# A change to a kernel

A Trainium2 kernel in raw Bass. Each change is traced through the code before it is run; then its result is given, and at the end why.

## The inputs

From the reference program:

~~~python
kernel_name = 'mk_conv_attn_hybrid_d4_conv_nhwc128_r4_fb3479'
~~~

The reference program's inputs, by name, type and shape:

~~~text
x: float32 [4, 16, 16, 32]
L0_conv_w_qkv: float32 [32, 96]
L0_conv_b_qkv: float32 [96]
L0_conv_w_dw: float32 [96, 1, 3, 3]
L0_conv_b_dw: float32 [96]
L0_conv_pconv_off_w: float32 [4, 8, 8, 3, 3]
L0_conv_w_off: float32 [4, 18, 32]
L0_conv_b_off: float32 [4, 18]
L0_conv_pconv_mask_w: float32 [8, 8, 3, 3]
L0_conv_w_mask: float32 [9, 32]
L0_conv_b_mask: float32 [9]
L0_conv_w_proj: float32 [32, 32]
L0_conv_b_proj: float32 [32]
L1_conv_reduction_kernel: float32 [32, 4]
L1_conv_attention_kernel: float32 [4, 4]
L1_conv_conv_kernels: float32 [4, 3, 3, 32, 32]
L1_conv_bias: float32 [4, 32]
L1_conv_bn_scale: float32 [32]
L1_conv_bn_bias: float32 [32]
L1_conv_bn_mean: float32 [32]
L1_conv_bn_var: float32 [32]
L2_attn_Wq: float32 [32, 32]
L2_attn_Wk: float32 [32, 32]
L2_attn_Wv: float32 [32, 32]
L2_ffn_router_w: float32 [32, 8]
L2_ffn_router_b: float32 [8]
L2_ffn_expert_w: float32 [8, 32, 32]
L2_ffn_expert_b: float32 [8, 32]
L3_attn_mask: bool [4, 1024]
L3_attn_wq_w: float32 [512, 32]
L3_attn_wq_b: float32 [512]
L3_attn_wk_w: float32 [512, 32]
L3_attn_wk_b: float32 [512]
L3_attn_wv_w: float32 [512, 32]
L3_attn_wv_b: float32 [512]
L3_attn_dense_w: float32 [32, 512]
L3_attn_dense_b: float32 [32]
L3_ffn_sigma: float32 [16]
L3_ffn_phi: float32 [1024, 16]
L3_ffn_M_u: float32 [4, 3, 32, 32]
L3_ffn_M_phi_plus: float32 [4, 16, 32, 32]
L3_ffn_M_phi_minus: float32 [4, 16, 32, 32]
L3_ffn_log_weights: float32 [4]
L3_ffn_gumbel: float32 [4]
~~~

## The kernel

This version passes the check below. Parts that the changes do not touch are left out, as marked.

~~~python
from contextlib import ExitStack
import concourse.bass as bass
from concourse import mybir
F32 = mybir.dt.float32
BF16 = mybir.dt.bfloat16
ALU = mybir.AluOpType
ACT = mybir.ActivationFunctionType
AX = mybir.AxisListType
P = 128
B, H, W, C = 4, 16, 16, 32
N = H * W
NH = N // P
T = B * NH
G, HC, K2 = 4, 8, 9
TAPS = 5
J = G * K2
NOFF = J * 2 + K2
KV = 2 * HC
SLOT = 4 * KV
HP, WP = H + 2, W + 2
E = 8
NHEAD, D = 16, 32
HG = NHEAD * D // P
NF = 16
KU = 3
NSC = 4
STU = 2 * NF * D + KU * D
DH = NHEAD * D
HCOLS = 2 * D + 2
ROUND = 1.5 * 2.0 ** 23
BANK = 512
CST = (("ident", P), ("bmask", B), ("base", NH * 2 * J), ("boff", NOFF), ("pidx", 2), ("cs", 2 * NH),
# ... lines 33 to 35 left out
FRONT = (("wqkv", 3 * P), ("wdw", 27), ("bqkv", 3), ("bdw", 3), ("select", P), ("bmask8", B))
AROUND = (0, 1, 2, 3, 5, 6, 7, 8)
PWK = 5 * HC + C
# ... lines 39 to 42 left out
XT = P + 1
LAGS = P + XT
PARITY = 2 * 3 * (P // 2)
TURN = (("cs_out", N), ("expand", NHEAD * D))
NPART = 3 * NHEAD
MQ, QK, LQ, SQ = (E * C + E) // 4, 2 * DH // 4, 3 * DH // 4, STU // 4
def width(block):
    return sum(n for _, n in block)
def columns(tensor, block):
    out, at = {}, 0
    for name, n in block:
        out[name] = tensor[:, at:at + n]
        at += n
    return out
class Steps:
    def __init__(self, semaphore, names):
        self.sem, self.names, self.said = semaphore, names.split(), 0
        assert len(set(self.names)) == len(self.names)
    def __getitem__(self, name):
        return self.names.index(name) + 1
    def step(self, name):
        assert self.names[self.said] == name, (self.names[self.said], name)
        self.said += 1
        return 1
def hybrid(nc, x_ch, cst_d, front_d, pw_d, l1_d, attk_d, l2_d, moe_d, moeb_d, l3w_d, l3b_d, l3_d, turn_d, sigma_d, stu_d, toep_d, parity_d, out, DBG=()):
    with ExitStack() as ctx:
        def sb(name, shape, dt=F32):
            return ctx.enter_context(nc.sbuf_tensor(name, shape, dt))
        def sem(name):
            return ctx.enter_context(nc.semaphore(name))
# ... lines 73 to 113 left out
        w4 = sb("w4", [P, T * J * 4])
# ... lines 115 to 120 left out
        arena = sb("arena", [P, 15296])
# ... lines 122 to 124 left out
        pexp = sb("pexp", [P, J])
        psum_ = sb("psum_", [P, T * G])
        pinv = sb("pinv", [P, T * G])
        w4p = sb("w4p", [P, 2 * J * 4])
# ... lines 129 to 192 left out
        linw_d = nc.dram_tensor("lin_split", (3, C + 1, 3 * DH), BF16).ap()
        moew_d = nc.dram_tensor("moe_split", (3, C + 1, E * C + E), BF16).ap()
        stuw_d = nc.dram_tensor("stu_split", (3, C, STU), BF16).ap()
# ... lines 196 to 215 left out
        rows_d = nc.dram_tensor("index_rows", (T * J, P), BF16).ap()
        ps = ctx.enter_context(nc.psum_tensor("ps", [P, 8, BANK], F32))
        d_x, d_cst, d_front, d_pw, d_l1, d_l2, d_moe, d_l3, d_stu, d_toep, d_parity, d_late, d_out = (
            sem("loaded_" + n) for n in ("x", "cst", "front", "pw", "l1", "l2", "moe", "l3", "stu", "toep", "parity", "late", "out"))
        v0 = Steps(sem("vector_front"), "spare neg1 pos1 ahead identb npidx base stats moments eps xg "
                   + "qdiag " + " ".join(f"q{t}" for t in range(TAPS)) + " qsum k0 s20 s21 s30 s31 "
                   + " ".join(f"k{t}" for t in range(1, TAPS)) + " ksum"
                   + " pos gate clamp near0 near1 near index rest0 rest2 away hat0a low0 low2 hat0 rest1 rest3 gate1 sigmoid maskx"
                   + " low1 low3 hatm w4")
        a0 = Steps(sem("scalar_front"), "warm kdiag q k v comp s00 s01 s10 s11 qtok high0 high2 sigexp rows mid0 mid2 vconv"
                   " high1 high3 mid1 mid3 hat1a hat1")
# ... lines 227 to 231 left out
        d_rows = sem("index_rows_stored")
        d_den = sem("loaded_denominators")
        d_moe_out, d_lin_out, d_stu_out = (sem(n + "_split_stored") for n in ("moe", "lin", "stu"))
        d_moe_in, d_lin_in, d_stu_in = (sem(n + "_split_loaded") for n in ("moe", "lin", "stu"))
        d_ix = tuple(sem(f"index_loaded_{i}") for i in range(3))
        s_bc = sem("index_spread")
        s_bce = sem("index_copied")
        s_oh = sem("onehot_ready")
        s_gp = sem("samples_in_psum")
        s_ge = sem("samples_copied")
        s_pv = sem("values_product")
        s_px = sem("attention_exp")
        s_oa = sem("onehot_distance")
        s_os = sem("onehot_by_scalar")
        def unit_steps(u):
            names = []
            if u >= 2:
                names += [f"logit{u - 2}", f"peak{u - 2}"]
            if u >= 1:
                names += [f"keys{u - 1}"]
            if u >= 2:
                names += [f"w4p{u - 2}", f"part{u - 2}"]
            if u >= 1:
                names += [f"dots{u - 1}"]
            if u >= 3:
                names += [f"mixed{u - 3}"]
            if u >= 1:
                names += [f"wdots{u - 1}"]
            return names
        L = T - 1
        v1 = Steps(sem("vector_units"), " ".join(n for u in range(T) for n in unit_steps(u))
                   + f" logit{L - 1} peak{L - 1} keys{L} dots{L} w4p{L - 1} wdots{L} logit{L} peak{L} values{L - 1} mixed{L - 2} mixed{L - 1} w4p{L} values{L} mixed{L} inv att")
        t1 = Steps(sem("tensor_corner_sums"), f"corners{L - 2}")
        t2 = Steps(sem("tensor_conv"), "attT proj poolred katt conv x2T")
        a2 = Steps(sem("scalar_conv"), "attT poolred kexp y1")
        v2 = Steps(sem("vector_conv"), "x1 stats moments eps xpad pool poolbd kmax kneg kinv katt mix0 mix1 mix2 mix3"
                   " mixbd0 mixbd1 mixbd2 bmix bsum binv bcent bshift x2 x2t")
        LN = "sum cen sq var eps ln "
        v3 = Steps(sem("vector_attn"), LN + "kc score0 " + " ".join(f"score{b + 1} first{b} second{b} neg{b}" for b in range(B - 1))
# ... lines 271 to 281 left out
        a5 = Steps(sem("scalar_linear"), "pm0 pd0 s1a pm1 pd1 " + " ".join(f"ek{t} vc{t}" for t in range(T))
                   + " eq0 eq1 eq2 eq3 kv0 kv1 eq4 eq5 eq6 eq7 kv2 kv3")
        t5 = Steps(sem("tensor_linear"), "st0 k0 v0 k1 v1 st1 " + " ".join(f"k{t} v{t}" for t in range(2, T))
                   + " q0 q1 q2 q3 kv0 kv1 q4 q5 kv2 q6 q7 kv3 den dsum "
                   + "ex0 ex1 ex2 ex3 ex4 ex5 ex6 ex7 out0 fold0 out1 fold1")
# ... lines 287 to 292 left out
        a6 = Steps(sem("scalar_stu"), "pm0 pd0 s1a pm1 pd1 vp0 vp1 vp2 vp3 ar0 x5p0 vp4 vp5 vp6 vp7")
        t6 = Steps(sem("tensor_stu"), "st0 v0 v1 st1 " + " ".join(f"v{t}" for t in range(2, T)) + " out")
        block = ctx.enter_context(nc.Block())
        img = lambda ap: ap.rearrange("p (y x) -> p y x", y=H)
# ... lines 297 to 310 left out
        NV = T // 2
        tce = lambda ap: ap.rearrange("p (t c e) -> p t c e", e=E, c=C)
        def half_of(ap, q):
            return ap.rearrange("p (q n) -> p q n", q=2)[:, q, :]
        def parts_of(q):
            return half_of(parts, q).rearrange("p (t r c) -> p t r c", r=4, c=C)
        def stacked_half(q):
            return ps[:, 6 + q, :].bitcast(BF16)[:, 0:BANK]
        tiles4 = lambda ap: ap.rearrange("p (t c) -> p t c", c=C)
        def small(q):
            return ps[:, 6 + q, 0:KU * BANK // 4], ps[:, 6 + q, KU * BANK // 4:]
        TILES = [(r * B + b, r, b) for q in range(2) for r in range(2) for b in (2 * q, 2 * q + 1)]
        arp = ar_v.rearrange("p (i r q n) -> p i r q n", i=KU, r=2, q=2)
        x5pv = x5p.rearrange("p (r q n) -> p r q n", r=2, q=2)
        EB = (3, 4, 6, 7, 5, 0)
        psb = [ps[:, i, :].bitcast(BF16) for i in range(2)]
        image_and_pair = lambda i: (i // 4 * 2 + i % 2, i // 2 % 2)
        AR_BANK = 4
        S_BANK, M_BANK = 6, 7
# ... lines 330 to 335 left out
        QUARTERS = [(j, slice(j * C, (j + 1) * C)) for j in range(4)]
        BROWS = slice(2 * C, 2 * C + 3)
        GROUPS = tuple((at, min(8, J - at)) for at in range(0, J, 8))
        GRP = len(GROUPS)
        def rep(ap, n):
            return ap.unsqueeze(len(ap.shape)).broadcast_to(list(ap.shape) + [n])
        groups = lambda u: GRP * (u + 1)
        OWN = J // 4
        PARTS = 4
        index_parts = lambda u: PARTS * ((u + 2) // 3)
        SB = (2, 3, 4, 5)
        ROWS = T * J // 3
        turned_index = ps[:, 7, :].bitcast(BF16)[0:ROWS, 0:3 * P]
        KEYS = 4 * HC
        def table_part(i, part):
            if i % 2:
                return tabv[:, i // 2, part, :, KEYS:SLOT].rearrange("p s (d k) -> p s d k", k=4)
            return tabv[:, i // 2, part, :, 0:KEYS].rearrange("p s (k d) -> p s k d", k=4)
        def corners(i):
            return ps[:, TB[i], :].rearrange("p (k s d) -> p s d k" if i % 2 else "p (k s d) -> p s k d", k=4, s=B * G)
        def table_rest(i):
            return rest[:, i * BANK:(i + 1) * BANK].rearrange("p (s a c) -> p s a c", s=B * G, a=HC if i % 2 else 4)
        def samples(u, part):
            return gv[:, u // NH % 2, part, u % NH * J:(u % NH + 1) * J, :]
        def keys_product(engine, u):
            q = q_tok[:, u * C:(u + 1) * C].rearrange("p (g d) -> p g d", g=G)
            return engine.tensor_tensor(
                out=prod_k.rearrange("p (g n d) -> p g n d", g=G, d=HC),
                in0=samples(u, 0).rearrange("p (g s) (n d) -> p g (s n) d", g=G, d=HC),
                in1=q.unsqueeze(2).broadcast_to([P, G, 4 * K2, HC]), op=ALU.mult)
        def values_product(engine, u, groups=range(G)):
            w = half_of(w4p[:], u % 2).rearrange("p (g s n) -> p g s n", g=G, s=K2)
            for g in groups:
                ins = engine.tensor_tensor(
                    out=prod_v[u % 2].rearrange("p (g d s n) -> p g d s n", g=G, d=HC, s=K2)[:, g],
                    in0=samples(u, 1).rearrange("p (g s) (d n) -> p g d s n", g=G, n=4)[:, g],
                    in1=w[:, g].unsqueeze(1).broadcast_to([P, HC, K2, 4]), op=ALU.mult)
            return ins
        TB = (4, 5, 6, 3)
        IB = (0, 1, 2)
        def shifted_queries(copy, r, s):
            tap = AROUND[4 * s + r]
            dy, dx = tap // 3 - 1, tap % 3 - 1
            rows, at = slice(r * C, (r + 1) * C), (dy + 1) * W + dx + 1
            cols = slice(max(0, -dx), W - max(0, dx))
            return copy(q_st[rows, s, :, cols], img(ps[rows, 7, at:at + N])[:, :, cols])
        def heads_products(hg):
            return ps[:, 4 + hg, 0:B * HCOLS].rearrange("p (b n) -> p b n", b=B)
        @block.sync
        def _(sp):
            sp.dma_start(x[:], x_ch).then_inc(d_x, 16)
# ... lines 387 to 406 left out
            for u in range(1, T):
                for part in range(PARTS):
                    if u >= 2:
                        sp.wait_ge(s_gp, GRP * (u - 2) + part + 1)
                    js = slice(part * J // PARTS, (part + 1) * J // PARTS)
                    sp.dma_start(ixb[u % 3][:, js, :].rearrange("p j n -> p (j n)"),
                                 rows_d[u * J:(u + 1) * J, :][js].rearrange("j n -> (j n)").unsqueeze(0).broadcast_to([P, J // PARTS * P]))\
                        .then_inc(d_ix[u % 3], 16)
            def rows_first(ap):
                return ap.rearrange("t c n -> c t n")
# ... lines 417 to 429 left out
            for j, rows in QUARTERS:
# ... lines 431 to 435 left out
                sp.dma_start(rows_first(linw_d[:, C:C + 1, head]), lin3[one, :, LQ + QK:]).then_inc(d_lin_out, 16)
            sp.wait_ge(s_gp, groups(T - 1))
            sp.wait_ge(d_lin_out, 16 * 16)
            for k in range(3):
# ... lines 440 to 469 left out
            sp.wait_ge(d_out, 16)
        @block.gpsimd
        def _(pool_e):
            nc.gpsimd.memset(qkv_pad[:], 0.0).then_inc(g0.sem, g0.step("qkvpad"))
            nc.gpsimd.memset(q_flat[:], 0.0).then_inc(g0.sem, g0.step("qpad"))
            nc.gpsimd.memset(q_stack, 0.0).then_inc(g0.sem, g0.step("stackpad"))
            nc.gpsimd.memset(kv[:], 0.0).then_inc(g0.sem, g0.step("kvpad"))
            nc.gpsimd.memset(x1_pad[:], 0.0).then_inc(g0.sem, g0.step("xpad"))
            def power(out_ap, in_ap, exponent, name):
                nc.gpsimd.tensor_tensor(out=out_ap, in0=in_ap, in1=exponent, op=ALU.pow).then_inc(g0.sem, g0.step(name))
            pool_e.wait_ge(d_cst, 16)
            pool_e.wait_ge(v0.sem, v0["eps"])
            power(rstd[:, 0:1], var_eps[:, 0:1], c["neghalf"][:, 0:1], "rstd0")
            pool_e.wait_ge(d_front, 16)
            for t in range(K2):
                ins = nc.gpsimd.tensor_scalar(taps_v[:, t * P:(t + 1) * P], ident, f["wdw"][:, 2 * K2 + t:2 * K2 + t + 1],
                                              None, ALU.mult)
            ins.then_inc(g0.sem, g0.step("vdiag"))
            pool_e.wait_ge(d_l1, 32)
            nc.gpsimd.tensor_scalar(bn_var_eps[:], p1["bnvar"], 1e-5, None, ALU.add).then_inc(g0.sem, g0.step("bnvar"))
            pool_e.wait_ge(g0.sem, g0["bnvar"])
            power(bn_inv[:], bn_var_eps[:], c["neghalf"][:, 0:1], "bninv")
            pool_e.wait_ge(d_stu, 80)
            power(sig4[:], stu_sig[:], c["quarter"][:, 0:NF // 2], "sigma")
            nc.gpsimd.memset(fold2[:], 0.0).then_inc(g0.sem, g0.step("foldz"))
            pool_e.wait_ge(g0.sem, g0["foldz"])
            nc.gpsimd.tensor_copy(fold2[0:2 * D, 0:D], c["fold"][0:2 * D, :]).then_inc(g0.sem, g0.step("folda"))
            pool_e.wait_ge(g0.sem, g0["folda"])
            nc.gpsimd.tensor_copy(fold2[2 * D:P, D:2 * D], c["fold"][2 * D:P, :]).then_inc(g0.sem, g0.step("foldb"))
            pool_e.wait_ge(g0.sem, g0["foldb"])
            pool_e.wait_ge(v0.sem, v0["w4"])
            pool_e.wait_ge(a0.sem, a0["hat1"])
            for u in range(T - 2):
                pool_e.wait_ge(v1.sem, v1[f"part{u}"])
                values_product(nc.gpsimd, u, range(G - 1)).then_inc(s_pv, 1)
            pool_e.wait_ge(v2.sem, v2["eps"])
            power(rstd[:, 0:1], var_eps[:, 0:1], c["neghalf"][:, 0:1], "rstd1")
            pool_e.wait_ge(v3.sem, v3["eps"])
            pool_e.wait_ge(g0.sem, g0["rstd1"])
            power(rstd[:], var_eps[:], c["neghalf"], "rstd2")
            pool_e.wait_ge(t3.sem, t3["pv"])
            pool_e.wait_ge(g0.sem, g0["rstd2"])
            nc.gpsimd.memset(stack2[BROWS, :], 1.0).then_inc(g0.sem, g0.step("ones"))
            for name, v, before in (("rstd3", v4, (g0, "ones")), ("rstd4", v5, (g0, "gated")), ("rstd5", v6, (g0, "rstd41"))):
                for half in range(2):
                    cols = slice(half * T // 2, (half + 1) * T // 2)
                    pool_e.wait_ge(v.sem, v[f"eps{half}"])
                    pool_e.wait_ge(before[0].sem, before[0][before[1]])
                    power(rstd[:, cols], var_eps[:, cols], c["neghalf"][:, cols], f"{name}{half}")
                    before = (g0, f"{name}{half}")
                if v is v4:
                    pool_e.wait_ge(a4.sem, a4["experts"])
                    pool_e.wait_ge(v4.sem, v4["esel"])
                    nc.gpsimd.tensor_tensor(out=tce(gated[:, NV * E * C:]),
                                            in0=experts.rearrange("p (t e c) -> p t c e", e=E, c=C),
                                            in1=chosen[:].rearrange("p (t e) -> p t e", e=E)[:, NV:].unsqueeze(2)
                                            .broadcast_to([P, T - NV, C, E]), op=ALU.mult).then_inc(g0.sem, g0.step("gated"))
        @block.scalar
        def _(act):
            act.dma_start(cst[:], cst_d).then_inc(d_cst, 16)
            def copy(out_ap, in_ap, steps, name, scale=1.0):
                nc.scalar.activation(out_ap, in_ap, ACT.Copy, scale=scale).then_inc(steps.sem, steps.step(name))
# ... lines 532 to 561 left out
            def table_high(i):
                act.wait_ge(t0.sem, t0[f"table{i}"])
                copy(table_part(i, 0), corners(i), a0, f"high{i}")
            def table_mid(i):
                act.wait_ge(v0.sem, v0[f"rest{i}"])
                copy(table_part(i, 1), table_rest(i), a0, f"mid{i}")
# ... lines 568 to 573 left out
            def index_group(i):
                act.wait_ge(s_bc, i + 1)
                nc.scalar.activation(ixb[0][:, 4 * i:4 * i + 4, :].rearrange("p j n -> p (j n)"),
                                     ps[:, IB[i % 3], :], ACT.Copy).then_inc(s_bce, 1)
# ... lines 578 to 586 left out
            table_high(3)
            index_group(2)
            table_mid(1)
            table_mid(3)
            for i in range(3, 5):
                index_group(i)
            def sample_group(u, i):
                n, (at, count) = GRP * u + i, GROUPS[i]
                b, at = u // NH, u % NH * J + at
                act.wait_ge(s_gp, n + 1)
                if i == 0 and u >= 4:
                    act.wait_ge(s_pv, u - 3)
                nc.scalar.activation(gv[:, b % 2, :, at:at + count, :],
                                     ps[:, SB[n % len(SB)], 0:count * SLOT].rearrange("p (s a d) -> p a s d", s=count, a=2),
                                     ACT.Copy).then_inc(s_ge, 1)
            def unit_exp(u):
                act.wait_ge(v1.sem, v1[f"peak{u}"])
                at = (u % NH * B + u // NH) * G
                for g in range(G):
                    ins = nc.scalar.activation(pexp[:, g * K2:(g + 1) * K2], logit[:, g * K2:(g + 1) * K2], ACT.Exp,
                                               scale=-1.0, bias=peak[:, g:g + 1], accum_out=psum_[:, at + g:at + g + 1])
                ins.then_inc(s_px, 1)
            for i in range(5, 9):
                index_group(i)
            act.wait_ge(v0.sem, v0["away"])
            nc.scalar.activation(hat1, away, ACT.Abs, bias=neg1[:]).then_inc(a0.sem, a0.step("hat1a"))
            act.wait_ge(a0.sem, a0["hat1a"])
            nc.scalar.activation(hats.rearrange("p (n z) -> p n z", z=2)[:, :, 1], hat1, ACT.Relu,
                                 bias=pos1[:], scale=-1.0).then_inc(a0.sem, a0.step("hat1"))
            def split(parts, t, src, name, done_by):
                act.wait_ge(tw.sem, tw[done_by])
                copy(parts[:, t, :] if len(src.shape) == 2 else parts[:, t, :].rearrange("p (b n) -> p b n", b=2), src, aw, name)
            def weights_prepared(u):
                if u == 0:
                    act.wait_ge(d_l3, 9 * 16)
                    bias = lin_raw[:, LQ:LQ + QK]
                    nc.scalar.activation(bias, bias, ACT.Identity, bias=pos1[:]).then_inc(aw.sem, aw.step("bias"))
                    copy(nidentb[:], ident, aw, "nident", -1.0)
                    act.wait_ge(d_moe, 8 * 16)
                    copy(moe3[:, 0, :], moe_raw[:], aw, "mh")
                elif u == 3:
                    act.wait_ge(tw.sem, tw["wd3"])
                    copy(lin_raw[:].rearrange("p (b n) -> p b n", b=2)[:, :, QK:], dense_ps, aw, "wv")
                    act.wait_ge(aw.sem, aw["wv"])
                    copy(lin3[:, 0, :], lin_raw[:], aw, "lh")
                elif u == 5:
                    split(moe3, 1, moe_ps, "mm", "m1")
                elif u == 7:
                    split(moe3, 2, moe_ps, "ml", "m2")
            def distances(u):
                act.wait_ge(d_ix[u % 3], 16 * index_parts(u))
                if u >= 2:
                    act.wait_ge(s_gp, groups(u - 2))
                nc.scalar.activation(ohv[:, u % 2, 1, J - OWN:, :], ixb[u % 3][:, J - OWN:, :], ACT.Abs, bias=npidx[:])\
                    .then_inc(s_oa, 1)
            def own_one_hots(u):
                act.wait_ge(s_oa, u)
                nc.scalar.activation(ohv[:, u % 2, 1, J - OWN:, :], ohv[:, u % 2, 1, J - OWN:, :], ACT.Relu,
                                     bias=pos1[:], scale=-1.0).then_inc(s_os, 1)
# ... lines 646 to 661 left out
            act.wait_ge(t2.sem, t2["poolred"])
            nc.scalar.activation(pool_red[:].rearrange("p (b c) -> p b c", b=B), rep(ps[0:4, 2, 0:B], C), ACT.Relu).then_inc(a2.sem, a2.step("poolred"))
            act.wait_ge(vz.sem, vz["zneg"])
            nc.scalar.activation(soft[:], zsel[:], ACT.Exp, bias=zmax[:], accum_out=zsum[:])\
# ... lines 666 to 702 left out
            def middle(v, a, q):
                act.wait_ge(v.sem, v[f"pr{q}"])
                copy(parts_of(q)[:, :, 1, :], tiles4(half_of(lsq, q)), a, f"pm{q}")
                copy(parts_of(q)[:, :, 3, :], parts_of(q)[:, :, 0, :], a, f"pd{q}")
# ... lines 707 to 727 left out
            def heads_copied(hg):
                copy(mcv[:, hg].rearrange("p b s e -> p b (s e)"), heads_products(hg)[:, :, 0:2 * D], a5, f"kv{hg}")
# ... lines 730 to 753 left out
        def _(dve):
            nv = nc.vector
            def layernorm(src, v, pool_step):
                X = tok(src)
# ... lines 758 to 770 left out
            def less_mean(src, v, q):
                xq = tiles4(half_of(src, q))
                nv.reduce_sum(half_of(lsum[:], q), xq, axis=AX.X).then_inc(v.sem, v.step(f"sum{q}"))
                dve.wait_ge(v.sem, v[f"sum{q}"])
                nv.scalar_tensor_tensor(out=tiles4(half_of(lcen, q)), in0=rep(half_of(lsum[:], q), C), scalar=-1.0 / C,
                                        in1=xq, op0=ALU.mult, op1=ALU.add).then_inc(v.sem, v.step(f"cen{q}"))
            def variance(v, q):
                squares(v, q)
                mean_square(v, q)
            def squares(v, q):
                cen = half_of(lcen, q)
                dve.wait_ge(v.sem, v[f"cen{q}"])
                nv.tensor_tensor(out=half_of(lsq, q), in0=cen, in1=cen, op=ALU.mult).then_inc(v.sem, v.step(f"sq{q}"))
            def mean_square(v, q):
                dve.wait_ge(v.sem, v[f"sq{q}"])
                nv.reduce_sum(half_of(lvar[:], q), tiles4(half_of(lsq, q)), axis=AX.X).then_inc(v.sem, v.step(f"var{q}"))
                dve.wait_ge(v.sem, v[f"var{q}"])
                nv.tensor_scalar(half_of(var_eps[:], q), half_of(lvar[:], q), 1.0 / C, 1e-5, ALU.mult, ALU.add)\
                    .then_inc(v.sem, v.step(f"eps{q}"))
            def normalised(v, q, power_step):
                lnq = tiles4(half_of(ln[:], q))
                dve.wait_ge(g0.sem, g0[f"{power_step}{q}"])
                nv.tensor_tensor(out=lnq, in0=tiles4(half_of(lcen, q)), in1=rep(half_of(rstd[:], q), C), op=ALU.mult)\
                    .then_inc(v.sem, v.step(f"ln{q}"))
                dve.wait_ge(v.sem, v[f"ln{q}"])
                nv.tensor_copy(parts_of(q)[:, :, 0, :], lnq).then_inc(v.sem, v.step(f"ph{q}"))
                dve.wait_ge(v.sem, v[f"ph{q}"])
                nv.tensor_tensor(out=tiles4(half_of(lsq, q)), in0=lnq, in1=parts_of(q)[:, :, 0, :], op=ALU.subtract)\
                    .then_inc(v.sem, v.step(f"pr{q}"))
            def low(v, a, q):
                dve.wait_ge(a.sem, a[f"pm{q}"])
                nv.tensor_tensor(out=parts_of(q)[:, :, 2, :], in0=tiles4(half_of(lsq, q)), in1=parts_of(q)[:, :, 1, :],
                                 op=ALU.subtract).then_inc(v.sem, v.step(f"pl{q}"))
            def moments_of(src, v):
                nv.bn_stats(stats[:], src).then_inc(v.sem, v.step("stats"))
                dve.wait_ge(v.sem, v["stats"])
                nv.bn_aggr(moments[:], stats[:]).then_inc(v.sem, v.step("moments"))
                dve.wait_ge(v.sem, v["moments"])
                nv.tensor_scalar(var_eps[:, 0:1], moments[:, 1:2], 1e-5, None, ALU.add).then_inc(v.sem, v.step("eps"))
# ... lines 810 to 829 left out
            def tap_step(j, t, dst, name):
                win = qkvp[:, j, t // 3:t // 3 + H, t % 3:t % 3 + W]
                w = f["wdw"][:, j * K2 + t:j * K2 + t + 1]
                if t == 0:
                    nv.tensor_scalar(dst, win, w, f["bdw"][:, j:j + 1], ALU.mult, ALU.add)\
                        .then_inc(v0.sem, v0.step(name))
                else:
                    nv.scalar_tensor_tensor(out=dst, in0=win, scalar=w, in1=dst, op0=ALU.mult, op1=ALU.add)\
                        .then_inc(v0.sem, v0.step(name))
# ... lines 839 to 884 left out
            def table_rests(i):
                dve.wait_ge(a0.sem, a0[f"high{i}"])
                nv.tensor_tensor(out=table_rest(i), in0=corners(i), in1=table_part(i, 0), op=ALU.subtract)\
                    .then_inc(v0.sem, v0.step(f"rest{i}"))
            def table_low(i):
                dve.wait_ge(a0.sem, a0[f"mid{i}"])
                nv.tensor_tensor(out=table_part(i, 2), in0=table_rest(i), in1=table_part(i, 1), op=ALU.subtract)\
                    .then_inc(v0.sem, v0.step(f"low{i}"))
            def one_hots(u, half, between=()):
                js = slice(half * J // 2, (half + 1) * J // 2)
                if u == 0:
                    dve.wait_ge(s_bce, 5 if half == 0 else 9)
                else:
                    dve.wait_ge(d_ix[u % 3], 16 * index_parts(u))
                if u >= 2 and half == 0:
                    dve.wait_ge(s_gp, groups(u - 2))
                for q in range(2):
                    if q and half and u:
                        js = slice(js.start, J - OWN)
                    ins = nv.tensor_scalar(ohv[:, u % 2, q, js, :], ixb[u % 3][:, js, :], c["pidx"][:, q:q + 1],
                                           None, ALU.is_equal)
                    if between:
                        between[q](u - 2)
                ins.then_inc(s_oh, 1)
            def keys(u):
                dve.wait_ge(s_ge, groups(u))
                keys_product(nv, u).then_inc(v1.sem, v1.step(f"keys{u}"))
            def weights(u):
                if u >= 2:
                    dve.wait_ge(s_pv, min(u - 1, T - 2))
                dve.wait_ge(s_px, u + 1)
                nv.tensor_tensor(out=half_of(w4p[:], u % 2).rearrange("p (n k) -> p n k", k=4),
                                 in0=w4[:, u * J * 4:(u + 1) * J * 4].rearrange("p (n k) -> p n k", k=4),
                                 in1=rep(pexp[:], 4), op=ALU.mult).then_inc(v1.sem, v1.step(f"w4p{u}"))
            def value_part(u):
                dve.wait_ge(v1.sem, v1[f"w4p{u}"])
                values_product(nv, u, range(G - 1, G)).then_inc(v1.sem, v1.step(f"part{u}"))
            def key_sums(u):
                dve.wait_ge(v1.sem, v1[f"keys{u}"])
                nv.reduce_sum(dots[:], prod_k.rearrange("p (n d) -> p n d", d=HC), axis=AX.X)\
                    .then_inc(v1.sem, v1.step(f"dots{u}"))
            def weighted_dots(u):
                dve.wait_ge(v1.sem, v1[f"dots{u}"])
                nv.tensor_tensor(out=dots[:], in0=dots[:], in1=w4[:, u * J * 4:(u + 1) * J * 4], op=ALU.mult)\
                    .then_inc(v1.sem, v1.step(f"wdots{u}"))
            def logits(u):
                dve.wait_ge(v1.sem, v1[f"wdots{u}"])
                nv.reduce_sum(logit[:], dots[:].rearrange("p (n k) -> p n k", k=4), axis=AX.X)\
                    .then_inc(v1.sem, v1.step(f"logit{u}"))
            def peaks(u):
                dve.wait_ge(v1.sem, v1[f"logit{u}"])
                nv.tensor_reduce(peak[:], logit[:].rearrange("p (s k) -> p s k", k=K2), AX.X, ALU.min)\
                    .then_inc(v1.sem, v1.step(f"peak{u}"))
            def value_sums(u):
                b, h = u // NH, u % NH
                nv.reduce_sum(tokhb(att[:])[:, h, b, :], prod_v[u % 2].rearrange("p (n k) -> p n k", k=4 * K2), axis=AX.X)\
                    .then_inc(v1.sem, v1.step(f"mixed{u}"))
            def attention(u):
                if u >= 1:
                    keys(u - 1)
                if u >= 2:
                    weights(u - 2)
                    value_part(u - 2)
                if u >= 1:
                    key_sums(u - 1)
                if u >= 3:
                    dve.wait_ge(s_pv, u - 2)
                    value_sums(u - 3)
                if u >= 1:
                    weighted_dots(u - 1)
            def last_units():
                logits(L - 1)
                peaks(L - 1)
                keys(L)
                key_sums(L)
                weights(L - 1)
                weighted_dots(L)
                logits(L)
                peaks(L)
                values_here(L - 1)
                values_from_corners(L - 2)
                dve.wait_ge(v1.sem, v1[f"values{L - 1}"])
                value_sums(L - 1)
                weights(L)
                values_here(L)
                dve.wait_ge(v1.sem, v1[f"values{L}"])
                value_sums(L)
            def values_here(u):
                dve.wait_ge(v1.sem, v1[f"w4p{u}"])
                values_product(nv, u).then_inc(v1.sem, v1.step(f"values{u}"))
            def values_from_corners(u):
                b, h = u // NH, u % NH
                dve.wait_ge(t1.sem, t1[f"corners{u}"])
                nv.reduce_sum(tokhb(att[:])[:, h, b, :], corner_sums.rearrange("p (n s) -> p n s", s=K2), axis=AX.X)\
                    .then_inc(v1.sem, v1.step(f"mixed{u}"))
            table_rests(0)
            table_rests(2)
# ... lines 982 to 986 left out
            for u in range(T):
                if u == 0:
# ... lines 989 to 1002 left out
                    table_low(3)
                one_hots(u, 0, (logits, peaks) if u >= 2 else ())
                one_hots(u, 1)
                if u == 0:
                    dve.wait_ge(v0.sem, v0["maskx"])
                    dve.wait_ge(a0.sem, a0["hat1"])
                    hv = hats.rearrange("p (n a z) -> p n a z", a=2, z=2)
                    nv.tensor_tensor(out=hv[:, :, 0, :], in0=hv[:, :, 0, :], in1=rep(mask_x[:], 2), op=ALU.mult)\
                        .then_inc(v0.sem, v0.step("hatm"))
                    dve.wait_ge(v0.sem, v0["hatm"])
                    nv.tensor_tensor(out=w4[:].rearrange("p (n y z) -> p n y z", y=2, z=2), in0=rep(hv[:, :, 0, :], 2),
                                     in1=hv[:, :, 1, :].unsqueeze(2).broadcast_to([P, T * J, 2, 2]), op=ALU.mult)\
                        .then_inc(v0.sem, v0.step("w4"))
                attention(u)
            last_units()
            nv.reciprocal(pinv[:], psum_[:]).then_inc(v1.sem, v1.step("inv"))
            dve.wait_ge(v1.sem, v1["inv"])
            nv.tensor_tensor(out=att[:].rearrange("p (n d) -> p n d", d=HC), in0=att[:].rearrange("p (n d) -> p n d", d=HC),
                             in1=rep(pinv[:], HC), op=ALU.mult).then_inc(v1.sem, v1.step("att"))
            dve.wait_ge(t2.sem, t2["proj"])
            nv.scalar_tensor_tensor(out=x1[:], in0=ps[:, 1, 0:N], scalar=p1["bproj"], in1=x[:], op0=ALU.add, op1=ALU.add)\
# ... lines 1024 to 1195 left out
            def experts_sum(q):
                y = half_of(lsq, q)
                dve.wait_ge(v4.sem, v4["gated"])
                if q:
                    dve.wait_ge(g0.sem, g0["gated"])
                nv.reduce_sum(y, half_of(gated, q).rearrange("p (n e) -> p n e", e=E), axis=AX.X).then_inc(v4.sem, v4.step(f"y{q}"))
                dve.wait_ge(v4.sem, v4[f"y{q}"])
                nv.tensor_tensor(out=tiles4(y), in0=tiles4(y), in1=rep(half_of(rsum[:], q), C), op=ALU.mult)\
                    .then_inc(v4.sem, v4.step(f"ynorm{q}"))
                dve.wait_ge(v4.sem, v4[f"ynorm{q}"])
                nv.tensor_tensor(out=half_of(x4t, q), in0=half_of(x3t, q), in1=y, op=ALU.add).then_inc(v4.sem, v4.step(f"x4{q}"))
                dve.wait_ge(v4.sem, v4[f"x4{q}"])
            experts_sum(0)
# ... lines 1209 to 1236 left out
            def query_features(i):
                blk = slice(i * BANK, (i + 1) * BANK)
                dve.wait_ge(a5.sem, a5[f"eq{i}"])
                nv.scalar_tensor_tensor(out=fq[:, blk], in0=fq[:, blk], scalar=1.0, in1=ps[:, i % 4, :],
                                        op0=ALU.min, op1=ALU.max).then_inc(v5.sem, v5.step(f"fq{i}"))
# ... lines 1242 to 1250 left out
            def key_sums_spread(q):
                first, last = 2 * q, 2 * q + 2
                dve.wait_ge(t5.sem, t5[f"kv{last - 1}"])
                nv.tensor_copy(ks_sb[:].rearrange("p (g b s) -> p g b s", g=HG, b=B)[:, first:last],
                               ps[:, 4 + first:4 + last, 0:B * HCOLS].rearrange("p g (b n) -> p g b n", b=B)[:, :, :, 2 * D:])\
                    .then_inc(v5.sem, v5.step(f"ks{q}"))
                dve.wait_ge(v5.sem, v5[f"ks{q}"])
                nv.tensor_tensor(out=ks_bd.rearrange("p (g n h) -> p g n h", g=HG, h=NHEAD)[:, first:last],
                                 in0=rep(ks_sb[:].rearrange("p (g n) -> p g n", g=HG)[:, first:last], NHEAD),
                                 in1=c["headsel"].rearrange("p (g h) -> p g h", g=HG)[:, first:last].unsqueeze(2)
                                 .broadcast_to([P, 2, 2 * B, NHEAD]), op=ALU.mult).then_inc(v5.sem, v5.step(f"ksb{q}"))
# ... lines 1262 to 1279 left out
            def turned(q):
                dve.wait_ge(t5.sem, t5[f"out{q}"])
                nv.tensor_tensor(out=oc[:, q * N:(q + 1) * N], in0=ps[:, 1 + q, 0:N], in1=turns["cs_out"], op=ALU.mult)\
                    .then_inc(v5.sem, v5.step(f"oc{q}"))
            def centred(q):
                xq = half_of(x5t, q)
                dve.wait_ge(t5.sem, t5[f"fold{q}"])
                by_image = lambda ap: ap.rearrange("p (b h c) -> p b h c", b=2, h=NH)
                nv.tensor_tensor(out=by_image(xq), in0=by_image(half_of(x4d, q)),
                                 in1=ps[:, (0, 3)[q], 0:P].rearrange("p (h b c) -> p b h c", b=2, h=NH), op=ALU.add)\
                    .then_inc(v5.sem, v5.step(f"x5{q}"))
                dve.wait_ge(v5.sem, v5[f"x5{q}"])
                less_mean(x5t, v6, q)
# ... lines 1293 to 1322 left out
        def _(pe):
            def mm(out_ap, lhsT, rhs, start=True, stop=True):
                return nc.tensor.matmul(out_ap, lhsT, rhs, start=start, stop=stop)
            def occupied(n, bank, cols=slice(0, BANK)):
                for _ in range(n):
                    mm(ps[:, bank, cols], spare[:, 0:P], spare[:, 0:cols.stop - cols.start])
            def occupied_after(steps, *counts, bank):
                for name, n in counts:
                    pe.wait_ge(steps.sem, steps[name])
                    occupied(n, bank)
# ... lines 1333 to 1341 left out
            def taps_of(j, out_ap, diagonals, first, taps):
                for t in taps:
                    at = (t - first) * P
                    ins = mm(out_ap, diagonals[:, at:at + P], qkvp[:, j, t // 3:t // 3 + H, t % 3:t % 3 + W],
                             start=t == first, stop=t == K2 - 1)
                return ins
            def offsets_of(i, q):
                for h in range(NH):
                    ins = mm(ps[:, 2 + h, 0:B * NOFF], q[:, h * P:(h + 1) * P], comp_bd[:, i * B * NOFF:(i + 1) * B * NOFF],
                             start=i == 2, stop=i == 1)
                return ins
            def corner_tables(i):
                for k in range(4):
                    at = (i // 2) * P + (k // 2) * W + k % 2
                    ins = nc.tensor.transpose(ps[:, TB[i], k * P:(k + 1) * P], kvv[:, i % 2, at:at + P], ident)
                ins.then_inc(t0.sem, t0.step(f"table{i}"))
# ... lines 1358 to 1379 left out
            def index_group(i):
                if i >= 3:
                    pe.wait_ge(s_bce, i - 2)
                for q in range(4):
                    ins = mm(ps[:, IB[i % 3], q * P:(q + 1) * P],
                             index[:, 4 * i + q:4 * i + q + 1].broadcast_to([P, P]), identb[:])
                ins.then_inc(s_bc, 1)
# ... lines 1387 to 1404 left out
            def weights_prepared(u):
                def rest_of(out_ap, raw, parts):
                    mm(out_ap, ident, raw, stop=False)
                    for part in parts:
                        ins = mm(out_ap, nidentb[:], part, start=False, stop=part is parts[-1])
                    return ins
                def lin_rest(done):
                    for i in range(2):
                        cols = slice(i * LQ, (i + 1) * LQ)
                        ins = rest_of(lin_ps[:, i], lin_raw[:, cols], [lin3[:, t, cols] for t in range(done)])
                    return ins
                def values_by_dense(r):
                    if r:
                        pe.wait_ge(tw.sem, tw[f"wd{r - 1}"])
                    rows, at = slice(r * D, (r + 1) * D), slice(r * D, (r + 1) * D)
                    for hg in range(HG):
                        out = slice(hg * C, (hg + 1) * C)
                        dense = p3["dense"][rows, hg * D:(hg + 1) * D]
                        mm(dense_ps[out, 0, at], p3["wv"][rows, hg * P:hg * P + C], dense)
                        ins = mm(dense_ps[out, 1, at], p3["bv"][rows, 3 * hg:3 * hg + 1].broadcast_to([D, C]), dense)
                    ins.then_inc(tw.sem, tw.step(f"wd{r}"))
                if u == 1:
                    pe.wait_ge(d_l3, 9 * 16)
                    values_by_dense(0)
                    values_by_dense(1)
                elif u == 2:
                    values_by_dense(2)
                    values_by_dense(3)
                elif u == "selection":
                    pe.wait_ge(vz.sem, vz["nwpick"])
                    pe.wait_ge(d_stu, 80)
                    for j, rows in QUARTERS:
                        at = j % 2 * 256
                        mm(ps[rows, S_BANK, 0:256], wpick[:, 0:C], stu[:, at:at + 256], stop=False)
                    for j, rows in QUARTERS:
                        at = NF * D + j % 2 * 256
                        mm(ps[rows, S_BANK, 0:256], (wpick if j < 2 else nwpick)[:, 0:C], stu[:, at:at + 256], start=False)
                    for j, rows in QUARTERS:
                        at = 2 * NF * D + j * 24
                        ins = mm(ps[rows, S_BANK, 256:SQ], wpick[:, 0:C], stu[:, at:at + 24])
                    ins.then_inc(tw.sem, tw.step("sel"))
                elif u == 4:
                    pe.wait_ge(aw.sem, aw["mh"])
                    rest_of(moe_ps, moe_raw[:], [moe3[:, 0, :]]).then_inc(tw.sem, tw.step("m1"))
                elif u == 6:
                    pe.wait_ge(aw.sem, aw["mm"])
                    rest_of(moe_ps, moe_raw[:], [moe3[:, t, :] for t in range(2)]).then_inc(tw.sem, tw.step("m2"))
                elif u == "linear middle":
                    pe.wait_ge(aw.sem, aw["lh"])
                    lin_rest(1).then_inc(tw.sem, tw.step("l1"))
                elif u == "linear low":
                    pe.wait_ge(aw.sem, aw["lm"])
                    lin_rest(2).then_inc(tw.sem, tw.step("l2"))
                elif u == "mixer middle":
                    pe.wait_ge(aw.sem, aw["sh"])
                    rest_of(stu_ps, stu_raw[:], [stu3[:, 0, :]]).then_inc(tw.sem, tw.step("s1"))
                elif u == "mixer low":
                    pe.wait_ge(aw.sem, aw["sm"])
                    rest_of(stu_ps, stu_raw[:], [stu3[:, t, :] for t in range(2)]).then_inc(tw.sem, tw.step("s2"))
            for u in range(T):
                b = u // NH
                weights_prepared(u)
                for i, (at, count) in enumerate(GROUPS):
                    n = GRP * u + i
                    if n >= len(SB):
                        pe.wait_ge(s_ge, n - len(SB) + 1)
                    for j in range(at, at + count):
                        slot = j - at
# ... lines 1473 to 1478 left out
                        for q in range(2):
                            for part in range(3):
                                ins = mm(ps[:, SB[n % len(SB)], slot * SLOT:(slot + 1) * SLOT], ohv[:, u % 2, q, j, :],
                                         tabv[:, q, part, b * G + j // K2, :],
                                         start=(q, part) == (0, 0), stop=(q, part) == (1, 2))
                    ins.then_inc(s_gp, 1)
            def corners_of(u):
                for k in range(4):
                    ins = mm(corner_sums, ident, prod_v[u % 2].rearrange("p (m k) -> p k m", k=4)[:, k], start=k == 0, stop=k == 3)
                ins.then_inc(t1.sem, t1.step(f"corners{u}"))
            pe.wait_ge(s_ge, groups(T - 1))
            pe.wait_ge(s_pv, T - 2)
            corners_of(L - 2)
            weights_prepared("linear middle")
            occupied_after(v1, (f"values{L - 1}", 3), (f"mixed{L - 1}", 3), bank=6)
            weights_prepared("linear low")
            occupied_after(v1, (f"values{L}", 3), (f"mixed{L}", 2), bank=6)
            pe.wait_ge(v1.sem, v1["att"])
            for h in range(NH):
                ins = nc.tensor.transpose(ps[:, 0, h * P:(h + 1) * P], att[:, h * P:(h + 1) * P], ident)
            ins.then_inc(t2.sem, t2.step("attT"))
            pe.wait_ge(d_l1, 32)
            pe.wait_ge(a2.sem, a2["attT"])
            mm(ps[:, 1, 0:N], p1["wproj"], att_ch).then_inc(t2.sem, t2.step("proj"))
            occupied(3, 7)
# ... lines 1504 to 1548 left out
            def turned(b):
                pe.wait_ge(a3.sem, a3[f"exp{B + b}"])
                for r in range(3):
                    ins = nc.tensor.transpose(ps[:, b, r * P:(r + 1) * P], prob[:, (b * 3 + r) * P:(b * 3 + r + 1) * P],
                                              ident)
                ins.then_inc(t3.sem, t3.step(f"pt{b}"))
            def mixed_values(b):
                pe.wait_ge(*((v3.sem, v3[f"pt{b}"]) if b % 2 else (a3.sem, a3[f"pt{b}"])))
                blk = lambda r: prob_t[:, (b * 3 + r) * P:(b * 3 + r + 1) * P]
                vals = lambda h: vt[:, h * P + b * C:h * P + (b + 1) * C]
                first, second = (ps[:, 4, (h * B + b) * C:(h * B + b + 1) * C] for h in range(NH))
                mm(first, blk(0), vals(0))
                mm(second, blk(1), vals(0), stop=False)
                return mm(second, blk(2), vals(1), start=False)
# ... lines 1563 to 1571 left out
            def stack_half(v, a, t, q):
                pe.wait_ge(v.sem, v[f"pl{q}"])
                pe.wait_ge(a.sem, a[f"pd{q}"])
                for i in range(4):
                    ins = nc.tensor.transpose(stacked_half(q)[:, i * P:(i + 1) * P],
                                              parts[:, (4 * q + i) * P:(4 * q + i + 1) * P], identb[:])
                ins.then_inc(t.sem, t.step(f"st{q}"))
            def two_passes(out_ap, first, second, tokens_first=True):
                (l0, r0), (l1_, r1) = first, second
                nc.tensor.matmul(out_ap, l0, r0, start=True, stop=False)
                return nc.tensor.matmul(out_ap, l1_, r1, start=False, stop=True)
            BK = 2 * C + 3
# ... lines 1584 to 1622 left out
            def queries(hg):
                w = slice(hg * P, (hg + 1) * P)
                for half in range(2):
                    i, ts = 2 * hg + half, slice(half * BANK, (half + 1) * BANK)
                    if i >= 4:
                        pe.wait_ge(v5.sem, v5[f"fq{i - 4}"])
                    elif half == 0:
                        pe.wait_ge(v5.sem, v5[f"vs{4 + hg}"])
                    two_passes(ps[:, i % 4, :], (w1[:, w], stack1[:, ts]), (w2[0:BK, w], stack2[0:BK, ts]))\
                        .then_inc(t5.sem, t5.step(f"q{i}"))
            def keys_values(hg):
                for b in range(B):
                    for h in range(NH):
                        t = h * B + b
                        for r in range(4):
                            at = t * BANK + hg * P + r * D
                            ins = mm(ps[r * D:(r + 1) * D, 4 + hg, b * HCOLS:(b + 1) * HCOLS], fk[:, at:at + D],
                                     vcv[:, t, hg, r, :], start=h == 0, stop=h == NH - 1)
                ins.then_inc(t5.sem, t5.step(f"kv{hg}"))
# ... lines 1642 to 1682 left out
            def outputs(first):
                half, pair = first // 4, image_and_pair(first)[1]
                pe.wait_ge(v5.sem, v5[f"qn{first + 1}"])
                for hg in (2 * pair, 2 * pair + 1):
                    for b in (2 * half, 2 * half + 1):
                        n, rows = hg * B + b, slice(b % 2 * 2 * D, (b % 2 + 1) * 2 * D)
                        ins = mm(ps[rows, 1 + half, 0:N], mcs[:, n * 2 * D:(n + 1) * 2 * D],
                                 fqv[:, hg, :, b, :], start=hg == 0, stop=hg == HG - 1)
                if pair:
                    ins.then_inc(t5.sem, t5.step(f"out{half}"))
# ... lines 1693 to 1698 left out
            def fold(q):
                pe.wait_ge(v5.sem, v5[f"oc{q}"])
                for h in range(NH):
                    at = q * N + h * P
                    ins = mm(ps[:, (0, 3)[q], h * 2 * D:(h + 1) * 2 * D], oc[:, at:at + P], fold2[:])
                ins.then_inc(t5.sem, t5.step(f"fold{q}"))
            def by_parity(q):
                xq = half_of(x5t, q).rearrange("p (b h c) -> p b h c", b=2, h=NH)
                pe.wait_ge(v5.sem, v5[f"x5{q}"])
                for r in range(2):
                    for h in range(NH):
                        at = r * (PARITY // 2) + (1 - h) * (P // 2)
                        mm(small(q)[1][:, r * P // 2:(r + 1) * P // 2], parity[:, at:at + P], xq[:, :, h, :],
                           start=h == 0, stop=h == 1)
# ... lines 1713 to 1739 left out
            EVEN, ODD, BOTH = slice(0, P), slice(P, 2 * P), slice(0, 2 * P)
            def add(to, lags, values, **kw):
                return mm(ps[:, 4, to], lags, values, **{"start": False, "stop": False, **kw})
# ... lines 1743 to 1761 left out
def kernel(**inputs):
# ... lines 1763 to 1767 left out
    def pack(block, parts):
        return np.concatenate([np.asarray(parts[n], f32).reshape(-1, w) for n, w in block], axis=1)
    def rows(v, n=P):
        return np.broadcast_to(np.asarray(v, f32).reshape(1, -1), (n, np.size(v)))
    def images(v):
        v = np.asarray(v).reshape(C, -1)
        return np.concatenate([v] * B, axis=0)
    def diagonal(w):
        out = np.zeros((P, P), w.dtype)
        for b in range(B):
            out[b * C:(b + 1) * C, b * C:(b + 1) * C] = w
        return out
# ... lines 1780 to 1833 left out
    def stack(v):
        return np.concatenate([v] * 4, 0)
# ... lines 1836 to 1839 left out
    l3 = pack(L3, {"dense": a["L3_attn_dense_w"].T.reshape(HG, P, D).transpose(1, 0, 2).reshape(P, -1),
                   "denseb": rows(a["L3_attn_dense_b"]),
                   "wv": np.tile(a["L3_attn_wv_w"].reshape(HG, P, 1, C).transpose(1, 0, 2, 3), (1, 1, 4, 1)).reshape(P, -1),
                   "bv": np.repeat(a["L3_attn_wv_b"].reshape(HG, P).T, 3, 1)})
    angle = (1.57 * np.arange(N, dtype=f32) / N).astype(f32)
    turn_rows = lambda n: np.concatenate([np.tile(np.cos(angle), (n, 1)), np.tile(np.sin(angle), (n, 1)),
# ... lines 1846 to 1866 left out
    for name, v in host.items():
        v = np.ascontiguousarray(v, dtype=f32)
        arrays[f"in_{name}"] = v
        args.append(nc.dram_tensor(f"in_{name}", v.shape, F32, kind="ExternalInput").ap())
    args.append(nc.dram_tensor("out_x", (P, T * C), F32, kind="ExternalOutput").ap())
# ... lines 1872 to 1876 left out
~~~

## The check

Each version is built for the chip and then run in the instruction-level simulator with its race detector on. The run must end, and the outputs must be finite and agree with the reference within bounds. A version can fail by a data race, a semaphore race, a deadlock, NaN or inf, wrong values, a read of memory that it has not written, or a refusal by the build. The simulator fills memory that was never written with NaN and refuses most reads of bytes that still belong to an earlier tile.

## Change 1, to the kernel above

~~~diff
--- before.py
+++ after.py
@@ -241,6 +241,7 @@
         s_ge = sem("samples_copied")
         s_pv = sem("values_product")
         s_px = sem("attention_exp")
+        s_pw = sem("weights_by_gpsimd")
         s_oa = sem("onehot_distance")
         s_os = sem("onehot_by_scalar")
         def unit_steps(u):
@@ -249,12 +250,12 @@
                 names += [f"logit{u - 2}", f"peak{u - 2}"]
             if u >= 1:
                 names += [f"keys{u - 1}"]
-            if u >= 2:
-                names += [f"w4p{u - 2}", f"part{u - 2}"]
             if u >= 1:
                 names += [f"dots{u - 1}"]
             if u >= 3:
                 names += [f"mixed{u - 3}"]
+            if u >= 2:
+                names += [f"part{u - 2}"]
             if u >= 1:
                 names += [f"wdots{u - 1}"]
             return names
@@ -371,6 +372,10 @@
                     in0=samples(u, 1).rearrange("p (g s) (d n) -> p g d s n", g=G, n=4)[:, g],
                     in1=w[:, g].unsqueeze(1).broadcast_to([P, HC, K2, 4]), op=ALU.mult)
             return ins
+        def weights_product(engine, u):
+            return engine.tensor_tensor(out=half_of(w4p[:], u % 2).rearrange("p (n k) -> p n k", k=4),
+                                        in0=w4[:, u * J * 4:(u + 1) * J * 4].rearrange("p (n k) -> p n k", k=4),
+                                        in1=rep(pexp[:], 4), op=ALU.mult)
         TB = (4, 5, 6, 3)
         IB = (0, 1, 2)
         def shifted_queries(copy, r, s):
@@ -500,7 +505,15 @@
             pool_e.wait_ge(v0.sem, v0["w4"])
             pool_e.wait_ge(a0.sem, a0["hat1"])
             for u in range(T - 2):
-                pool_e.wait_ge(v1.sem, v1[f"part{u}"])
+                pool_e.wait_ge(s_px, u + 1)
+                if u >= 2:
+                    pool_e.wait_ge(v1.sem, v1[f"part{u - 2}"])
+                pool_e.wait_ge(v1.sem, v1[f"keys{u + 1}"])
+                weights_product(nc.gpsimd, u).then_inc(s_pw, 1)
+                if u >= 2:
+                    pool_e.wait_ge(v1.sem, v1[f"mixed{u - 2}"])
+                pool_e.wait_ge(s_ge, groups(u))
+                pool_e.wait_ge(s_pw, u + 1)
                 values_product(nc.gpsimd, u, range(G - 1)).then_inc(s_pv, 1)
             pool_e.wait_ge(v2.sem, v2["eps"])
             power(rstd[:, 0:1], var_eps[:, 0:1], c["neghalf"][:, 0:1], "rstd1")
@@ -596,11 +609,14 @@
                 act.wait_ge(s_gp, n + 1)
                 if i == 0 and u >= 4:
                     act.wait_ge(s_pv, u - 3)
+                    act.wait_ge(v1.sem, v1[f"part{u - 4}"])
                 nc.scalar.activation(gv[:, b % 2, :, at:at + count, :],
                                      ps[:, SB[n % len(SB)], 0:count * SLOT].rearrange("p (s a d) -> p a s d", s=count, a=2),
                                      ACT.Copy).then_inc(s_ge, 1)
             def unit_exp(u):
                 act.wait_ge(v1.sem, v1[f"peak{u}"])
+                if u:
+                    act.wait_ge(*((s_pw, u) if u < T - 1 else (v1.sem, v1[f"w4p{u - 1}"])))
                 at = (u % NH * B + u // NH) * G
                 for g in range(G):
                     ins = nc.scalar.activation(pexp[:, g * K2:(g + 1) * K2], logit[:, g * K2:(g + 1) * K2], ACT.Exp,
@@ -913,11 +929,9 @@
                 if u >= 2:
                     dve.wait_ge(s_pv, min(u - 1, T - 2))
                 dve.wait_ge(s_px, u + 1)
-                nv.tensor_tensor(out=half_of(w4p[:], u % 2).rearrange("p (n k) -> p n k", k=4),
-                                 in0=w4[:, u * J * 4:(u + 1) * J * 4].rearrange("p (n k) -> p n k", k=4),
-                                 in1=rep(pexp[:], 4), op=ALU.mult).then_inc(v1.sem, v1.step(f"w4p{u}"))
+                weights_product(nv, u).then_inc(v1.sem, v1.step(f"w4p{u}"))
             def value_part(u):
-                dve.wait_ge(v1.sem, v1[f"w4p{u}"])
+                dve.wait_ge(s_pw, u + 1)
                 values_product(nv, u, range(G - 1, G)).then_inc(v1.sem, v1.step(f"part{u}"))
             def key_sums(u):
                 dve.wait_ge(v1.sem, v1[f"keys{u}"])
@@ -942,14 +956,14 @@
             def attention(u):
                 if u >= 1:
                     keys(u - 1)
-                if u >= 2:
-                    weights(u - 2)
-                    value_part(u - 2)
                 if u >= 1:
                     key_sums(u - 1)
                 if u >= 3:
                     dve.wait_ge(s_pv, u - 2)
+                    dve.wait_ge(v1.sem, v1[f"part{u - 3}"])
                     value_sums(u - 3)
+                if u >= 2:
+                    value_part(u - 2)
                 if u >= 1:
                     weighted_dots(u - 1)
             def last_units():
@@ -1488,6 +1502,7 @@
                 ins.then_inc(t1.sem, t1.step(f"corners{u}"))
             pe.wait_ge(s_ge, groups(T - 1))
             pe.wait_ge(s_pv, T - 2)
+            pe.wait_ge(v1.sem, v1[f"part{L - 2}"])
             corners_of(L - 2)
             weights_prepared("linear middle")
             occupied_after(v1, (f"values{L - 1}", 3), (f"mixed{L - 1}", 3), bank=6)
~~~

### Trace

1. The hunks, in order.
   - A semaphore `s_pw` is added.
   - `unit_steps` drops `w4p` for units 0 to 5 and moves `part{u-2}` after `mixed{u-3}`.
   - `weights_product` is a shared helper: it writes half `u % 2` of `w4p` from `w4` and `pexp`.
   - The GpSimd loop over u = 0..5 now makes the weights and then three value groups in `prod_v[u % 2]`.
   - `sample_group` also waits `part{u-4}` (buffer `gv`).
   - `unit_exp` gains a wait before it rewrites `pexp`.
   - DVE `weights` calls the helper, and `value_part` waits `s_pw`.
   - `attention` is reordered, and `value_sums` gains a wait on `part`.
   - PE waits `part{L-2}` before `corners_of`.

2. Builder names. T = 8, L = 7.
   - Unit 1 lists keys0 dots0 wdots0.
   - Unit 2 lists logit0 peak0 keys1 dots1 part0 wdots1.
   - Unit 3 lists logit1 peak1 keys2 dots2 mixed0 part1 wdots2.
   - Unit 7 lists logit5 peak5 keys6 dots6 mixed4 part5 wdots6.
   - The issue order is `one_hots(u, 0, (logits, peaks))`, then keys, key_sums, value_sums, value_part, weighted_dots, the same sequence.
   - The tail from logit6 to att matches `last_units`, where w4p6 and w4p7 still exist.
   - New lookups: `part` 0..5, `keys` 1..6, `mixed` 0..3 and w4p6 all exist. The conditional in `unit_exp` evaluates `w4p{u - 1}` only at u = 7, so the `step` assertion and `names.index` hold.

3. Operands on GpSimd. `w4p`, `w4` and `pexp` come from `sb(...)`, so they are F32 in SBUF. The shapes are [P, 36, 4] on all three, since `half_of` gives 144 elements, the `w4` slice has 144, and `rep(pexp[:], 4)` broadcasts 36 by 4. The Trainium skill's bar is on PSUM for this engine, and no operand is there. `rep` is defined above the helper.

4. Does the GpSimd weight product read finished inputs? `w4` is covered by the earlier `pool_e.wait_ge(v0.sem, v0["w4"])`. `pexp` for u is covered by `pool_e.wait_ge(s_px, u + 1)`, whose increment sits on the last of the four exponentials; ScalarE is strict FIFO. The product to values read is closed by `pool_e.wait_ge(s_pw, u + 1)`, so the warning that consecutive Pool instructions are no barrier is met.

5. Can `w4p[u % 2]` be overwritten while still read?
   - Readers of unit u-2 are DVE `part{u-2}` and GpSimd's own values(u-2). The first is waited for directly.
   - The second is also covered by a chain. At u = 2 the loop waits `keys3`, which is issued in attention(4). Attention(3) had already waited `s_pv` ≥ 1, so values(0) was complete.
   - At u = 5, `keys6` is in attention(7), and attention(6) waited `s_pv` ≥ 4, covering values(3). That closes with semaphores, not just queue order.
   - On the tail, DVE weights(6) waits `s_pv` ≥ 5 (values(4)), and weights(7) waits `s_pv` ≥ 6. part4 and part5 are earlier on DVE, with later v1 waits passed between.

6. Can `pexp`, `logit` or `peak` be rewritten too soon?
   - `unit_exp(1)` waits `s_pw` ≥ 1, so weights(0) has read. `unit_exp(6)` waits ≥ 6, covering weights(5). `unit_exp(7)` waits w4p6, the DVE reader.
   - The removed DVE `weights` calls took `s_px` waits with them. The question is whether logits(1), in one_hots(3), can overwrite `logit` during exp(0).
   - value_part(0) in attention(2) waits `s_pw` ≥ 1, and that increment follows GpSimd's wait on `s_px` ≥ 1. The order is transitive. For logits(6), value_part(5) gives the same for exp(5). logits(7) follows weights(6), which waits `s_px` ≥ 7.

7. `prod_v`.
   - GpSimd writes groups 0 to 2 and DVE group 3. With layout `(g d s n)`, g is outermost, so the bytes are disjoint and concurrent writing is harmless.
   - GpSimd values(2) waits `mixed0`, and values(5) waits `mixed3`. DVE part(u) follows mixed{u-2} in its own queue, with the wait on `part{u-1}`, issued after mixed{u-2}, passed between.
   - value_sums(0) waits `s_pv` ≥ 1 and `part0`, both writers.
   - Unit 5 is read by PE: `s_pv` ≥ 6 and `part5` precede `corners_of(5)`. DVE rewrites `prod_v[1]` only in values_here(7), after `values_from_corners(5)` waited t1.
   - Could GpSimd's first write now arrive before an arena alias is free? `part0` formerly carried DVE progress through keys1 and `s_px`. The loop still waits `keys1` and `s_px` ≥ 1, so the waits of that prefix survive.

8. `gv`. Unit 4 reuses unit 0's slot (`b % 2`, `u % NH`). Readers are keys0, values(0) and part0. `s_pv` ≥ 1 and `part0` are both waited for, and keys0 precedes part0 in v1. GpSimd's reads are guarded by `s_ge` ≥ groups(u).

9. Is there a cycle?
   - In attention(u), value_part(u-2) waits for weights(u-2). Those need exp(u-2), `keys{u-1}` and `part{u-4}`. Keys are issued earlier in that attention, and the part two attentions before.
   - exp(u-2) waits weights(u-3), which needs `keys{u-2}` from attention(u-1). peak{u-2} is later than that, so nothing behind the exponential is required. For u = 4: exp(2) needs weights(1), which needs keys2 and exp(1).
   - GpSimd values(u) waits `mixed{u-2}` from attention(u+1), which only needs values(u-2).
   - sample_group(4) now needs values(0) and part0. Formerly values(0) already waited for part0, so exp(0) was already required ahead of it. values(0) newly needs keys1, in attention(2) before part0, and that needs samples of units 0 and 1 only.
   - At u = 7: exp(7) waits w4p6, issued in `last_units` before logits(7), and w4p6 needs exp(6), earlier.
   - ScalarE's main ordering loop is partly left out, but each new wait is met by work that the old wait chain already required.

10. Semaphore increments: `s_pw` comes only from GpSimd, one per unit; v1 comes only from DVE, in order; `s_pv`, `s_px` and `s_ge` keep a single producer each. No threshold can be met by a different increment.

11. Weighing. No fault was reached. The riskiest new access is the GpSimd rewrite of `w4p[u % 2]`, closed by the waits on `part{u - 2}` and `keys{u + 1}`; next is the loss of the DVE `s_px` wait, closed through `dve.wait_ge(s_pw, u + 1)`. The arithmetic is the same product on another engine. The remaining doubt is ScalarE's left-out ordering and arena aliases. The forecast is that the version passes.

Verdict before the run: it passes the check (chance of passing: 88 in 100).

### Result

The version passed the check. It also gave the right result on a Trainium2 chip.

## Why change 1 passed

A near version failed with a data race:

~~~text
RaceCondition: Single-core race (core 0)
READ(arena) without proper synchronization with prior op WRITE(arena) which is DVE instruction #129, but this READ is only synchronized with DVE instructions through #126.
Prior Instruction I-1007 : DVE TensorTensor wait:S[weights_by_gpsimd]>=6 out=[dt.float32@arena_set+12960:[[15296, 128], [1, 288]]] in=[dt.float32@arena_set+4320:[[15296, 128], [4, 8], [32, 9], [1, 4]], dt.float32@w4p_set+252:[[288, 128], [0, 8], [1, 36]]] op=AluOpType.mult  update:S[vector_units]++1
[cut]
~~~

From that version to this one:

~~~diff
--- before.py
+++ after.py
@@ -1503,4 +1503,5 @@
             pe.wait_ge(s_ge, groups(T - 1))
             pe.wait_ge(s_pv, T - 2)
+            pe.wait_ge(v1.sem, v1[f"part{L - 2}"])
             corners_of(L - 2)
             weights_prepared("linear middle")
~~~

The easiest place to break is PE's read of `prod_v[1]` in `corners_of(L - 2)`, unit 5. GpSimd writes groups 0 to 2 and DVE group 3, in `value_part(5)`. Before the change GpSimd waited `part{u}` before its product, so `pe.wait_ge(s_pv, T - 2)`, which is 6, also implied DVE's `part5`. Now GpSimd waits only `part{u - 2}`, and both writers start from `s_pw`; `s_pv` ≥ 6 therefore says nothing about `part5`. The added `pe.wait_ge(v1.sem, v1[f"part{L - 2}"])` restores it.

The near version lacked just that line. Its message names the write: DVE TensorTensor, wait `weights_by_gpsimd` ≥ 6 (unit 5), 288 elements (8 × 36, one group), `w4p` offset 252 = 144 + 3 × 36, incrementing `vector_units`. That is group 3 of unit 5, instruction #129, while the read was ordered only through #126. The reading instruction is cut from the message; it is likely PE's matmul in `corners_of`, since that wait is the only differing line.

The rule comes from the message: a read must be ordered after every prior write of the same bytes. The Trainium skill adds that engines run in parallel and order only through semaphores. What the near version would do on a chip: not run.

The trace in hindsight. Step 7 decided it: both `s_pv` ≥ 6 and `part5` precede `corners_of(5)`. Step 11 ranked the `w4p` rewrite as riskiest instead, though the near run failed on `prod_v`.

Step 9 has false words. `mixed{u-2}` "only needs values(u-2)": `value_sums` also waits `part{u-2}`. "values(0) newly needs keys1": the old loop waited `part0`, which already followed `keys1` on DVE, as step 7 itself says. "needs samples of units 0 and 1 only": `keys1` also follows unit 2's one-hots on DVE, which wait for index loads. None of these makes a cycle.

Step 9 rested on ScalarE's left-out ordering, step 7 on arena aliases. The pass settles both doubts for the simulated run.

To carry over. When an engine stops waiting for another writer of the same buffer, recheck every reader that waited only on that engine's semaphore: it may now need a wait on each writer.
